# A change to a kernel

A Trainium2 kernel in raw Bass. Each change is traced through the code before it is run; then its result is given, and at the end why.

## The inputs

From the reference program:

~~~python
kernel_name = 'mk_decoder_postln_d4_seqx_r8_cb5e9e'
~~~

The reference program's inputs, by name, type and shape:

~~~text
x: float32 [32, 128, 128]
ctx_768: float32 [32, 77, 96]
mask_BxS_bf1: bool [32, 128]
mask_BxS2_bf1: bool [32, 77]
L0_attn_W_Q: float32 [32, 128, 32]
L0_attn_W_K: float32 [32, 128, 32]
L0_attn_W_V: float32 [256, 128, 1]
L0_attn_W_O: float32 [256, 1, 128]
L0_attn_b_Q: float32 [32, 32]
L0_attn_b_K: float32 [32, 32]
L0_attn_b_V: float32 [256, 1]
L0_attn_virtual_k: float32 [16, 32, 32]
L0_attn_virtual_v: float32 [16, 256, 1]
L0_xattn_Wq: float32 [128, 512]
L0_xattn_Wk: float32 [96, 512]
L0_xattn_Wv: float32 [96, 512]
L0_xattn_Wo: float32 [512, 128]
L0_xattn_bo: float32 [128]
L0_ffn_norm_scale: float32 [128]
L0_ffn_gate_w: float32 [128, 8]
L0_ffn_gate_b: float32 [8]
L0_ffn_mlp1_w: float32 [8, 128, 512]
L0_ffn_mlp1_b: float32 [8, 512]
L0_ffn_mlp2_w: float32 [8, 256, 128]
L0_ffn_mlp2_b: float32 [8, 128]
L1_attn_Wq: float32 [128, 128]
L1_attn_bq: float32 [128]
L1_attn_Wk: float32 [128, 128]
L1_attn_bk: float32 [128]
L1_attn_Wv: float32 [128, 128]
L1_attn_bv: float32 [128]
L1_attn_Wo: float32 [128, 128]
L1_attn_bo: float32 [128]
L1_xattn_w_q: float32 [128, 128]
L1_xattn_b_q: float32 [128]
L1_xattn_w_k: float32 [96, 128]
L1_xattn_b_k: float32 [128]
L1_xattn_w_v: float32 [96, 128]
L1_xattn_b_v: float32 [128]
L1_xattn_w_o: float32 [128, 128]
L1_xattn_b_o: float32 [128]
L1_ffn_router_w: float32 [128, 8]
L1_ffn_w1: float32 [8, 128, 128]
L1_ffn_w2: float32 [8, 128, 128]
L1_ffn_shared_gate_up: float32 [128, 256]
L1_ffn_shared_down: float32 [128, 128]
L1_ffn_shared_gate_w: float32 [128, 1]
L2_attn_Wq: float32 [128, 1024]
L2_attn_Wk: float32 [128, 1024]
L2_attn_Wv: float32 [128, 1024]
L2_attn_Wg: float32 [128, 1024]
L2_attn_bg: float32 [1024]
L2_attn_Wo: float32 [1024, 128]
L2_attn_ln1_w: float32 [128]
L2_attn_ln1_b: float32 [128]
L2_attn_ln2_w: float32 [128]
L2_attn_ln2_b: float32 [128]
L2_attn_W1: float32 [128, 512]
L2_attn_b1: float32 [512]
L2_attn_W2: float32 [512, 128]
L2_attn_b2: float32 [128]
L2_xattn_Wq: float32 [128, 128]
L2_xattn_Wk: float32 [96, 128]
L2_xattn_Wv: float32 [96, 128]
L2_xattn_W_film_in: float32 [128, 256]
L2_xattn_b_film_in: float32 [256]
L2_xattn_W_film_out: float32 [128, 256]
L2_xattn_b_film_out: float32 [256]
L2_xattn_g_norm_in: float32 [128]
L2_xattn_b_norm_in: float32 [128]
L2_xattn_g_norm_out: float32 [128]
L2_xattn_b_norm_out: float32 [128]
L2_xattn_g_ffn: float32 [128]
L2_xattn_b_ffn: float32 [128]
L2_xattn_W1: float32 [128, 512]
L2_xattn_b1: float32 [512]
L2_xattn_W2: float32 [512, 128]
L2_xattn_b2: float32 [128]
L2_xattn_log_dt: float32 [128]
L2_xattn_A_re: float32 [128, 64]
L2_xattn_A_im: float32 [128, 64]
L2_xattn_C_re: float32 [128, 64]
L2_xattn_C_im: float32 [128, 64]
L2_xattn_D_skip: float32 [128]
L2_xattn_mod_gate: float32 []
L2_ffn_Wg: float32 [128, 8]
L2_ffn_W1: float32 [8, 128, 512]
L2_ffn_b1: float32 [8, 512]
L2_ffn_W2: float32 [8, 512, 128]
L2_ffn_b2: float32 [8, 128]
L3_attn_Wq: float32 [128, 128]
L3_attn_bq: float32 [128]
L3_attn_Wk: float32 [128, 128]
L3_attn_bk: float32 [128]
L3_attn_Wv: float32 [128, 128]
L3_attn_bv: float32 [128]
L3_xattn_Wq: float32 [128, 128]
L3_xattn_bq: float32 [128]
L3_xattn_Wk: float32 [128, 96]
L3_xattn_bk: float32 [128]
L3_xattn_Wv: float32 [128, 96]
L3_xattn_bv: float32 [128]
L3_xattn_Wo: float32 [128, 128]
L3_xattn_bo: float32 [128]
L3_ffn_scale: float32 [128]
L3_ffn_centroids: float32 [8, 128]
L3_ffn_up_w: float32 [8, 128, 512]
L3_ffn_down_w: float32 [8, 256, 128]
~~~

## The kernel

This version passes the check below. Parts that the changes do not touch are left out, as marked.

~~~python
import math
from collections import namedtuple
from contextlib import ExitStack, contextmanager
import concourse.bass as bass
from concourse import mybir
ACT = mybir.ActivationFunctionType
ALU = mybir.AluOpType
AXX = mybir.AxisListType.X
F32 = mybir.dt.float32
U8 = mybir.dt.uint8
BF16 = mybir.dt.bfloat16
B_ALL = 32
P = 128
NB = 8
# ... lines 15 to 22 left out
def sublayer(nc, names):
    with ExitStack() as ctx:
# ... lines 25 to 33 left out
        for v in nums[1:] + [None]:
            if v is None or v != prev + 1:
                nc.gpsimd.sem_clear(range(first, prev + 1))
# ... lines 37 to 54 left out
def dve_ln_apply(nc, dve, E, s, k, src, dst, scale=None, shift=None):
# ... lines 56 to 70 left out
def dve_layernorm(nc, dve, E, s, k, src, dst, scale=None, shift=None):
# ... lines 72 to 75 left out
def act_layernorm(nc, act, E, s, k):
    act.wait_ge(s.ln_var, k + 1)
    nc.scalar.activation(E.ln_std[k % 8][:], E.ln_mv[k % 8][:, :, 1], ACT.Sqrt,
                         bias=E.eps5[:]).then_inc(s.ln_std, 1)
def act_rstd(nc, act, E, s, k):
    act.wait_ge(s.ln_var, k + 1)
    nc.scalar.activation(E.ln_std[k % 8][:], E.ln_mv[k % 8][:, :, 1], ACT.Ln, bias=E.eps5[:]).then_inc(s.ln_std, 1)
# ... lines 83 to 104 left out
    E.x_all = t("x_res", [P, B_ALL, P]); E.ctx_all = t("ctx_T", [DC, B_ALL, L])
    E.vmask_all = t("vmask8", [P, B_ALL, L], U8); E.tmask_all = t("tmask8", [P, B_ALL], U8)
    E.act_warm = t("act_warm", [P, 1])
    E.ln_stats = [t(f"ln_stats{i}", [P, GB, 6]) for i in range(8)]
    E.ln_mv = [t(f"ln_mv{i}", [P, GB, 2]) for i in range(8)]
    E.ln_std = [t(f"ln_std{i}", [P, GB]) for i in range(8)]
    E.ln_rstd = [t(f"ln_rstd{i}", [P, GB]) for i in range(8)]
    E.ps = ctx.enter_context(nc.psum_tensor("banks", [P, 8, 512], F32))
    def scratch(c):
        return lambda n, s: c.enter_context(nc.sbuf_tensor(f"{n}_{nc.next_id()}", s, F32))
    E.scratch = scratch
def l0_attn(nc, E):
    W, PS = E.w, E.ps
    NB = B_ALL
    H, D, DV, VK = 32, 32, 8, 16
    K = P + VK
    BV = H * 32
    SHIFT = [p if p % 16 >= 8 else p + 8 for p in range(32)]
    NJ = H * D // P
# ... lines 124 to 132 left out
    FIRST = ["X", "K0", "Q0", "V", "K1", "Q1", "K2", "Q2", "K3", "Q3"]
    def due(n):
        return [(item, n // NPR + 1) for item in TAKE[n % NPR]] if n // NPR + 1 < NP else []
    with sublayer(nc, "cst vkc one xt_ps xt kq_ps raw flip0 flip1 cosm sinm rot v_ps v s_ps mx sub_a sub ex pt_ps pt z_ps shuf lnz rz zt o_ps res" + LN) as (s, ctx):
# ... lines 137 to 152 left out
        place = {item: k for k, item in enumerate(order)}
# ... lines 154 to 175 left out
        with nc.Block() as block:
# ... lines 177 to 279 left out
            def _(act):
                nc.scalar.preload_act_table_set(EXP_LN)
                def take(item, p):
# ... lines 283 to 298 left out
                    bias = W.bq if a else W.bk
                    for jj in range(2):
                        ins = nc.scalar.activation(RAW[:, q % 2, a, jj, :], bank[:, jj * PTOK:(jj + 1) * PTOK], ACT.Identity,
                                                   bias=bias[:, 2 * r + jj:2 * r + jj + 1])
# ... lines 303 to 355 left out
            def _(dve):
# ... lines 357 to 394 left out
                def spread(m):
                    dve.wait_ge(s.z_ps, 2 * m + 2)
                    nc.vector.stream_shuffle(RZ[:, m % 2], z_of(m), SHIFT).then_inc(s.shuf, 1)
# ... lines 398 to 425 left out
def l0_xattn(nc, E, prefetch=()):
    W, PS = E.w, E.ps
    H, D = 8, 64
    NJ = H * D // P
# ... lines 430 to 433 left out
    with sublayer(nc, "xt_ps xt u_ps ua ud vz pz rb s_ps mx sub ex sm rz nm pt_ps pt zt_ps zt o_ps res w_ld" + LN) as (s, ctx):
# ... lines 435 to 449 left out
        def done(eng, u):
            if u % 2 == 0:
                eng.wait_ge(s.ua, u // 2 + 1)
            else:
                eng.wait_ge(s.ud, u // 2 + 1)
        with nc.Block() as block:
            @block.sync
            def _(sp):
                for dst, src in prefetch:
                    sp.dma_start(dst, src).then_inc(s.w_ld, 16)
                if prefetch:
                    sp.wait_ge(s.w_ld, 16 * len(prefetch))
# ... lines 462 to 605 left out
def moe(nc, E, kind, prefetch=(), store=None):
    W, PS = E.w, E.ps
    NB = B_ALL
# ... lines 609 to 615 left out
    NPAIR = NG // 2
# ... lines 617 to 628 left out
        gp, k = divmod(u, S)
# ... lines 630 to 641 left out
    place = {item: k for k, item in enumerate(order)}
    with sublayer(nc, "rm_stats rm_var rm_m2 rm_ms rm_std rm_rstd tn two xt_ps xt cn cn_ps cn_row lg_ps lg lgz m8 m8m rep sel sub ex "
# ... lines 644 to 679 left out
        with nc.Block() as block:
            @block.tensor
            def _(pe):
# ... lines 683 to 738 left out
                def down(u):
# ... lines 740 to 752 left out
                    if kind == "silu":
                        w2 = [W.sd[:] if e == NE else W.w2[:, e, :]]
                    else:
                        w2 = [W.w2[:, e, j, :] for j in range(hb)]
# ... lines 757 to 769 left out
                def bias(gp):
                    for g in (2 * gp, 2 * gp + 1):
                        pe.wait_ge(s.wtT, g + 1)
                        side_free(pe, f"B{g}")
                        for b in range(GB):
                            ins = nc.tensor.matmul(side(f"B{g}")[:, b * P:(b + 1) * P], WTT[:, g % 2, b * P:(b + 1) * P], W.b2, start=True, stop=True)
                        ins.then_inc(s.b2_ps, 1)
# ... lines 777 to 793 left out
            def _(sp):
                for dst, part in prefetch:
                    sp.dma_start(dst, part).then_inc(s.w_ld, 16)
                if prefetch:
                    sp.wait_ge(s.w_ld, 16 * len(prefetch))
# ... lines 799 to 807 left out
            def _(act):
                def root(gp):
                    act.wait_ge(s.rm_ms, gp + 1)
                    nc.scalar.activation(std[:, gp % 2], ms[:, gp % 2], ACT.Ln, bias=eps[:]).then_inc(s.rm_std, 1)
# ... lines 812 to 834 left out
                def final_root(gp):
                    act.wait_ge(s.f_var, gp + 1)
                    nc.scalar.activation(FLV[:], FMV[:, :, 1], ACT.Ln, bias=E.eps5[:]).then_inc(s.f_ln, 1)
# ... lines 838 to 869 left out
                for u, (e, g) in enumerate(units):
                    if u >= 2 and kind in ("gelu", "silu"):
                        act.wait_ge(s.y_ps, u - 1)
                    if kind == "gelu":
                        for j in range(4):
                            act.wait_ge(s.h_ps, first[u] + j + 1)
                            ins = nc.scalar.activation(HT[:, u % 2, j, :], PS[:, (first[u] + j) % 4, :], ACT.Gelu,
                                                       bias=W.b1[:, e, j:j + 1]).then_inc(s.act_done, 1)
# ... lines 878 to 970 left out
            def _(dve):
# ... lines 972 to 1118 left out
                if kind == "gated":
                    nc.vector.memset(HALF[:], -0.5)
                    nc.vector.tensor_tensor(CN[:], W.gw, W.gw, ALU.mult).then_inc(s.cn, 1)
                if kind == "swiglu":
                    nc.vector.tensor_copy(b1p[:], W.b1[:, :, 0, :])
                    nc.vector.tensor_scalar(b1lin[:], W.b1[:, :, 1, :], 1.0, None, ALU.add).then_inc(s.b1, 1)
                    dve.wait_ge(s.b1, 1)
# ... lines 1126 to 1172 left out
                dve.wait_ge(s.f_rs, NPAIR)
# ... lines 1174 to 1179 left out
SORTED = 8 * ROWS + 8 * P
ROW = 132
RESULTS = 2 * ROWS + (2 * B_ALL + 8) * P
def routed(nc, E, kind, rows, results, prefetch=(), store=None):
    W, PS = E.w, E.ps
    NB = B_ALL
# ... lines 1186 to 1188 left out
    NPAIR = NB // PB
    rms = kind in ("swiglu", "gated")
    K = 1 if kind == "gated" else 2
    NT = K * NB + NE - 1
    hb = {"swiglu": 2, "gelu": 4, "gated": 2}[kind]
    UP = 4 * P
    B1 = 4 if K == 2 else 0
    FIRST = UP + B1
# ... lines 1197 to 1200 left out
    LD, WB, ST, HELD = 8, 4, 4, 8
# ... lines 1202 to 1204 left out
    with sublayer(nc, "rm_stats rm_var rm_m2 rm_ms rm_std rm_rstd src xt_ps xt cn cn_ps cn_row lg_ps lg m8 m8m rep sel sub ex selx den rden wt "
# ... lines 1206 to 1221 left out
        BASE = sb("BASE", [P, NPAIR + 1, NE]); POS = sb("POS", [P, PB, NE]); IND = sb("IND", [P, PB, NE])
# ... lines 1223 to 1225 left out
        GE = sb("GE", [P, NT, NE]); GS = sb("GS", [P, NT, NE]); EJ = sb("EJ", [P, NT]); RW = sb("RW", [P, NT])
        LIM = sb("LIM", [P, NT]); AWAY = sb("AWAY", [P, NT]); DUMP = sb("DUMP", [P, NT])
        EJI = typed("EJI", [P, NT], mybir.dt.int32); RWI = typed("RWI", [P, NT], mybir.dt.int32)
        XR = sb("XR", [P, LD, ROW]); WR = sb("WR", [P, WB, STAGED]); XC = sb("XC", [P, 2, P]); HT = sb("HT", [P, 2, hb, P])
        T1 = sb("T1", [P, 2, 2, P]); T2 = sb("T2", [P, 2, 2, P]); T3 = sb("T3", [P, 2, 2, P])
        Y = sb("Y", [P, ST, P]); DST = typed("DST", [P, ST], mybir.dt.uint32)
        FST = sb("FST", [P, 2, GB, 6]); FMV = sb("FMV", [P, 2, GB, 2]); FLV = sb("FLV", [P, 2, GB]); FRS = sb("FRS", [P, 2, GB]); FNM = sb("FNM", [P, 2, GB])
        loads = (s.ld0, s.ld1, s.ld2, s.ld3, s.ld4, s.ld5, s.ld6, s.ld7)
        fetched = (s.g0, s.g1, s.g2, s.g3, s.g4, s.g5, s.g6, s.g7)
        stored = E.stored
        def rows_of(g):
            return slice(g * GB, (g + 1) * GB)
        def turn_bank(g):
            return PS[:, g % 2, :]
        def logit_bank(gp):
            return PS[:, 2 + gp % 2, 0:PB * NE]
# ... lines 1242 to 1249 left out
        def held(eng, table, j, top):
            n = min(HELD, NT - j)
            regs = [eng.alloc_register(f"held{nc.next_id()}") for _ in range(n)]
            eng.load(regs, table[0:1, j:j + n])
            return [eng.snap(r, donate=True, min_val=0, max_val=top) for r in regs]
        def expert(e, part):
            return W.wall.rearrange("p e n -> p (e n)")[:, bass.ds(e * STAGED + part[0], part[1] - part[0])]
        def staged(eng, j):
            for who, sem in (("act", s.copy_act), ("pool", s.copy_pool), ("dve", s.copy_dve)):
                if who in copies:
                    eng.wait_ge(sem, j + 1)
        with nc.Block() as block:
            @block.tensor
            def _(pe):
# ... lines 1264 to 1289 left out
                def spread(gp):
                    pe.wait_ge(s.wt, gp + 1)
                    for g in (2 * gp, 2 * gp + 1):
                        if g >= 1:
                            pe.wait_ge(s.wtt, g)
                        for b in range(GB):
                            ins = nc.tensor.transpose(PS[0:NE, 6, b * P:(b + 1) * P], WT[:, gp % 2, (g % 2) * GB + b, :], E.ident)
                        ins.then_inc(s.wt_ps, 1)
                def bias(gp):
                    for g in (2 * gp, 2 * gp + 1):
                        pe.wait_ge(s.wtt, g + 1)
                        if g >= 1:
                            pe.wait_ge(s.base, g)
                        for b in range(GB):
                            ins = nc.tensor.matmul(PS[:, 7, b * P:(b + 1) * P], WTT[:, g % 2, b * P:(b + 1) * P], W.b2, start=True, stop=True)
                        ins.then_inc(s.b2_ps, 1)
# ... lines 1306 to 1334 left out
                pe.wait_ge(s.const, 2)
                for gp in range(NPAIR):
                    if gp + 1 < NPAIR:
                        turn(gp + 1)
# ... lines 1339 to 1347 stand in the diff
                for j in range(NT + 2):
                    if j < NT:
                        turn_rows(j)
                    if 1 <= j <= NT:
                        up(j - 1)
                    if j >= 2:
                        down(j - 2)
            @block.sync
            def _(sp):
                for dst, part in prefetch:
                    sp.dma_start(dst, part).then_inc(s.w_ld, 16)
                sp.wait_ge(s.tab, 1)
                at = held(nc.sync, RWI, 0, SORTED - P)
                sp.wait_ge(E.moved, 16 * K * NB)
                for j in range(NT):
                    if j >= LD:
                        sp.wait_ge(s.t_ps, j - LD + 1)
                        sp.wait_ge(s.dst, j - LD + 1)
                        if K == 2:
                            sp.wait_ge(s.y_sb, j - LD + 1)
                    sp.dma_start(XR[:, j % LD, :], rows[bass.ds(at[j % HELD], P), :]).then_inc(loads[j % LD], 16)
                    if (j + 1) % HELD == 0 and j + 1 < NT:
                        at = held(nc.sync, RWI, j + 1, SORTED - P)
                for o in range(ST):
                    sp.wait_ge(stored[o], 16 * len(range(o, NT, ST)))
                took = results[0:K * ROWS].rearrange("(k p t) d -> p k (t d)", k=K, p=P)
                for g in range(NG):
                    sp.dma_start(G[:, g], took[:, :, g * GT:(g + 1) * GT]).then_inc(fetched[g], 16)
                if prefetch:
                    sp.wait_ge(s.w_ld, 16 * len(prefetch))
                if store is not None:
                    for g in range(NG):
# ... lines 1380 to 1383 left out
            def _(act):
                def root(gp):
                    act.wait_ge(s.rm_ms, gp + 1)
                    nc.scalar.activation(std[:, gp % 2], ms[:, gp % 2], ACT.Ln, bias=eps[:]).then_inc(s.rm_std, 1)
# ... lines 1388 to 1416 left out
                def columns_of_weights(gp):
                    for g in (2 * gp, 2 * gp + 1):
                        act.wait_ge(s.wt_ps, g + 1)
                        if g >= 2:
                            act.wait_ge(s.b2_ps, g - 1)
                        nc.scalar.copy(WTT[:, g % 2, :], PS[0:NE, 6, :]).then_inc(s.wtt, 1)
# ... lines 1423 to 1432 left out
                def bend(j):
# ... lines 1434 to 1438 left out
                    elif kind == "gelu":
                        if j >= 2:
                            act.wait_ge(s.y_ps, j - 1)
                        for c in range(4):
                            act.wait_ge(s.h_ps, 2 * j + 1 + c // 2)
                            ins = nc.scalar.activation(HT[:, j % 2, c, :], up_bank(j, c // 2)[:, (c % 2) * P:(c % 2 + 1) * P], ACT.Gelu,
                                                       bias=WR[:, j % WB, UP + c:UP + c + 1])
                        ins.then_inc(s.hid, 1)
                    else:
                        act.wait_ge(s.h_clip, 2 * j + 1)
                        if j >= 2:
                            act.wait_ge(s.hid, j - 1)
                        nc.scalar.activation(T2[:, j % 2], T1[:, j % 2], ACT.Silu, scale=SLOPE).then_inc(s.h_act, 1)
                def rows_out(j):
                    act.wait_ge(s.y_ps, j + 1)
                    if j >= ST:
                        act.wait_ge(stored[j % ST], 16 * (j // ST))
                    nc.scalar.activation(Y[:, j % ST, :], down_bank(j), ACT.Identity, scale=XR[:, j % LD, P + 1:P + 2]).then_inc(s.y_sb, 1)
                def final_root(g):
                    act.wait_ge(s.f_var, g + 1)
                    nc.scalar.activation(FLV[:, g % 2], FMV[:, g % 2, :, 1], ACT.Ln, bias=E.eps5[:]).then_inc(s.f_ln, 1)
                    act.wait_ge(s.f_ln, g + 1)
                    nc.scalar.activation(FRS[:, g % 2], FLV[:, g % 2], ACT.Exp, scale=-0.5).then_inc(s.f_rs, 1)
                def final_apply(g):
                    act.wait_ge(s.f_nm, g + 1)
                    for b in range(GB):
                        x = E.x[:, g * GB + b, :]
                        ins = nc.scalar.activation(x, x, ACT.Identity, bias=FNM[:, g % 2, b:b + 1], scale=FRS[:, g % 2, b:b + 1])
# ... lines 1467 to 1472 left out
                for gp in range(NPAIR):
                    if gp + 1 < NPAIR:
                        if rms:
                            root(gp + 1)
                        source(gp + 1)
                    if K == 2:
# ... lines 1479 to 1486 stand in the diff
                for j in range(NT + 2):
                    if "act" in copies and j < NT:
                        if j % HELD == 0:
                            es = held(nc.scalar, EJI, j, NE - 1)
                        stage(j, es[j % HELD])
                    if rms and j < NT:
                        columns(j)
                    if 1 <= j <= NT:
# ... lines 1495 to 1504 left out
            def _(pool):
                def move(gp):
# ... lines 1507 to 1512 left out
                    for i in range(PB):
                        t = gp * PB + i
                        for k in range(K):
                            nc.gpsimd.indirect_dma_start(out=rows, out_offset=bass.IndirectOffsetOnAxis(ap=IDX[:, k, t:t + 1], axis=0),
                                                         in_=SRC[:, t, k, :], in_offset=None,
                                                         bounds_check=SORTED - 1, oob_is_err=False).then_inc(E.moved, 16)
# ... lines 1519 to 1523 left out
                def send(j):
                    pool.wait_ge(s.dst, j + 1)
                    pool.wait_ge(s.y_sb, j + 1)
                    nc.gpsimd.indirect_dma_start(out=results, out_offset=bass.IndirectOffsetOnAxis(ap=DST[:, j % ST:j % ST + 1], axis=0),
                                                 in_=Y[:, j % ST, :], in_offset=None,
                                                 bounds_check=RESULTS - 1, oob_is_err=False).then_inc(stored[j % ST], 16)
# ... lines 1530 to 1547 left out
            def _(dve):
# ... lines 1549 to 1646 left out
                def table():
                    dve.wait_ge(s.total, NPAIR)
                    nc.vector.tensor_tensor(CNT[:], BASE[:, NPAIR, :], E.ebase, ALU.subtract).then_inc(s.cnt, 1)
# ... lines 1650 to 1663 left out
                    nc.vector.tensor_tensor(GS[:], GE[:], bc(STEP[:].unsqueeze(1), [P, NT, NE]), ALU.mult).then_inc(s.gs, 1)
# ... lines 1665 to 1670 left out
                    nc.vector.scalar_tensor_tensor(RW[:], E.tileno[:, 0:NT], float(P), RW[:], ALU.mult, ALU.add).then_inc(s.row, 1)
# ... lines 1672 to 1675 left out
                def padding():
# ... lines 1677 to 1685 left out
                    nc.vector.tensor_tensor(GS[:], GE[:], bc(DIFF[:].unsqueeze(1), [P, NT, NE]), ALU.mult).then_inc(s.gd, 1)
# ... lines 1687 to 1689 left out
                    nc.vector.scalar_tensor_tensor(LIM[:], E.tileno[:, 0:NT], -float(P), LIM[:], ALU.mult, ALU.add).then_inc(s.lim1, 1)
                    dve.wait_ge(s.lim1, 1)
                    nc.vector.tensor_scalar(LIM[:], LIM[:], VEND[:, 0:1], E.part[:, 0:1], ALU.add, ALU.is_le).then_inc(s.lim, 1)
                    dve.wait_ge(s.lim, 1)
                    nc.vector.tensor_scalar(AWAY[:], LIM[:], FAR, None, ALU.mult).then_inc(s.far, 1)
                def destination(j):
                    dve.wait_ge(loads[j % LD], 16 * (j // LD + 1))
                    if j >= ST:
                        dve.wait_ge(stored[j % ST], 16 * (j // ST))
                    nc.vector.tensor_scalar(DST[:, j % ST:j % ST + 1], XR[:, j % LD, P:P + 1], AWAY[:, j:j + 1], DUMP[:, j:j + 1],
                                            ALU.add, ALU.min).then_inc(s.dst, 1)
                def columns(j):
                    dve.wait_ge(s.t_ps, j + 1)
                    if j >= 2:
                        dve.wait_ge(s.h_ps, 2 * (j - 1))
                    nc.vector.tensor_copy(XC[:, j % 2, :], turned(j)).then_inc(s.xs, 1)
# ... lines 1706 to 1710 left out
                def clip(j):
                    b1 = WR[:, j % WB, UP:FIRST]
# ... lines 1713 to 1720 left out
                    for c in range(2):
                        ins = nc.vector.tensor_scalar(T3[:, j % 2, c, :], up_bank(j, 1)[:, c * P:(c + 1) * P], b1[:, 2 + c:3 + c], 8.0, ALU.add, ALU.min)
# ... lines 1723 to 1730 left out
                                                T1[:, j % 2].rearrange("p c q -> p (c q)"), ALU.mult).then_inc(s.hid, 1)
                    else:
                        dve.wait_ge(s.h_clip, 2 * j + 2)
                        nc.vector.scalar_tensor_tensor(HT[:, j % 2], T3[:, j % 2], -6.0, T2[:, j % 2], ALU.max, ALU.mult).then_inc(s.hid, 1)
                def rows_out(j):
                    dve.wait_ge(s.y_ps, j + 1)
                    if j >= ST:
                        dve.wait_ge(stored[j % ST], 16 * (j // ST))
                    if K == 2:
                        nc.vector.tensor_scalar(Y[:, j % ST, :], down_bank(j), XR[:, j % LD, P + 1:P + 2], None, ALU.mult).then_inc(s.y_sb, 1)
                    else:
                        nc.vector.tensor_copy(Y[:, j % ST, :], down_bank(j)).then_inc(s.y_sb, 1)
                def combine(g):
                    if K == 1:
                        dve.wait_ge(fetched[g], 16)
# ... lines 1746 to 1768 left out
                if kind == "gated":
                    nc.vector.memset(HALF[:], -0.5)
                    nc.vector.tensor_tensor(CN[:], W.gw, W.gw, ALU.mult).then_inc(s.cn, 1)
# ... lines 1772 to 1778 left out
                nc.vector.tensor_scalar(DUMP[:], E.tileno[:, 0:NT], float(P), E.part[:, 0:1], ALU.mult, ALU.add).then_inc(s.const, 1)
# ... lines 1780 to 1805 left out
                for j in range(NT + 3):
# ... lines 1807 to 1813 left out
                    if 1 <= j <= NT:
# ... lines 1815 to 1817 left out
                        if kind != "gelu":
                            gate(j - 1)
                    if j >= 2 and j - 2 < NT and kind != "swiglu":
                        rows_out(j - 2)
                for g in range(NG + 1):
                    if g < NG:
                        combine(g)
                        final_stats(g)
                    if g >= 1:
                        final_shift(g - 1)
        for h in (E.moved, *E.stored):
# ... lines 1829 to 1835 stand in the diff
    H, D = 16, 8
    NG = B_ALL // GB
    KW = P + 1
    NW = P + H
    with sublayer(nc, "xt_ps xt q_ps k_ps v_ps mq rq kb mk eq ek qf kf v one kv_ps ks kvd n_ps den rz zn zt_ps zt o_ps rb res nb" + LN) as (s, ctx):
# ... lines 1841 to 1848 left out
        with nc.Block() as block:
# ... lines 1850 to 1915 left out
            def _(act):
                nc.scalar.preload_act_table_set(EXP_LN)
                act.wait_ge(s.nb, 1)
                for i in range(-1, NG + 2):
# ... lines 1920 to 1931 left out
                    if g < NG:
# ... lines 1933 to 1935 left out
                        nc.scalar.activation(EQ[:, g % 2, :], bank_q, ACT.Relu, scale=-1.0, bias=NB_Q[:]).then_inc(s.mq, 1)
                        if g >= 2:
                            act.wait_ge(s.n_ps, g - 1)
                        nc.scalar.activation(QF[:, g % 2, :], bank_q, ACT.Relu, bias=W.bq).then_inc(s.rq, 1)
# ... lines 1940 to 2023 left out
def xattn16(nc, E, prefetch=()):
    W, PS = E.w, E.ps
    NB = B_ALL
# ... lines 2027 to 2032 left out
    with sublayer(nc, "xt_ps xt k_ps k kd v_ps v one q_ps q s_ps mx sub ex sm rz nm pt_ps pt z_ps zt o_ps rb res w_ld" + LN) as (s, ctx):
# ... lines 2034 to 2046 left out
        place = {item: k for k, item in enumerate(order)}
# ... lines 2048 to 2061 left out
        with nc.Block() as block:
# ... lines 2063 to 2137 left out
            def _(act):
                nc.scalar.preload_act_table_set(EXP_LN)
                def unit(g, u):
# ... lines 2141 to 2146 left out
                    elif u == 1:
# ... lines 2148 to 2150 left out
                        nc.scalar.activation(KT[:, g % 2].rearrange("p b l -> p (b l)"), bank[:, 0:CG], ACT.Identity, bias=W.bk).then_inc(s.k, 1)
                    elif u == 3:
# ... lines 2153 to 2155 left out
                        nc.scalar.activation(QT[:, g % 2, :], bank, ACT.Identity, bias=W.bq).then_inc(s.q, 1)
# ... lines 2157 to 2201 left out
            def _(sp):
                for dst, src in prefetch:
                    sp.dma_start(dst, src).then_inc(s.w_ld, 16)
                if prefetch:
                    sp.wait_ge(s.w_ld, 16 * len(prefetch))
# ... lines 2207 to 2254 left out
def l3_xattn(nc, E, **kw): xattn16(nc, E, **kw)
def gla(nc, E):
    W, PS = E.w, E.ps
    NG = B_ALL // GB
    D, C, NJ = 64, 64, 8
# ... lines 2260 to 2273 left out
    with sublayer(nc, "pair st var lnv rs nm xn xt gb u eg lg lm sq1 sq2 c1 c2 ss1 ss2 ssm lss rn n1 n2 va exs kqd rt dece dec t1 t2 qdt at s1 "
                      "o1 ot res") as (s, ctx):
        sb = E.scratch(ctx)
        ST = sb("ST", [P, GB, 6]); MV = sb("MV", [P, GB, 2]); LV = sb("LV", [P, GB]); RS = sb("RS", [P, GB]); NM = sb("NM", [P, GB])
# ... lines 2278 to 2284 left out
        def rows(k):
# ... lines 2286 to 2293 left out
        def ready(eng, u):
            eng.wait_ge(s.pair, POS[u] + 1)
        def freed(eng, n, t):
            if n == "X":
                eng.wait_ge(s.xt, t + 1)
            elif n == "G":
                eng.wait_ge(s.gb, t + 1)
            elif n == "K1":
                eng.wait_ge(s.c1, t + 1)
            elif n == "K2":
                eng.wait_ge(s.c2, t + 1)
            elif n == "V":
                eng.wait_ge(s.va, t + 1)
            elif n == "T1":
                eng.wait_ge(s.t1, t + 1)
            elif n == "T2":
                eng.wait_ge(s.t2, t + 1)
            elif n == "ES":
                eng.wait_ge(s.exs, t + 1)
            elif n == "DF":
                eng.wait_ge(s.dece, t + 1)
            elif n == "SC":
                eng.wait_ge(s.at, t + 1)
            elif n == "QS":
                eng.wait_ge(s.qdt, t + 1)
                eng.wait_ge(s.s1, t + 1)
            elif n == "O":
                eng.wait_ge(s.ot, t + 1)
            else:
                eng.wait_ge(s.res, t + 1)
        with nc.Block() as block:
# ... lines 2325 to 2405 left out
            def _(act):
                nc.scalar.preload_act_table_set(EXP_LN)
                for n, t in ORDER:
# ... lines 2409 to 2411 left out
                    if n == "ap":
                        act.wait_ge(s.var, t + 1)
                        nc.scalar.activation(LV[:], MV[:, :, 1], ACT.Ln, bias=E.eps5[:]).then_inc(s.lnv, 1)
# ... lines 2415 to 2422 left out
                    elif n == "X":
# ... lines 2424 to 2426 left out
                        nc.scalar.activation(XT[:, p], pr[:, 0:GT], ACT.Identity, bias=W.ln1b, scale=W.ln1w).then_inc(s.xt, 1)
# ... lines 2428 to 2455 left out
                    elif n == "l":
                        act.wait_ge(s.eg, t + 1)
                        nc.scalar.activation(LA[:, p], LA[:, p], ACT.Ln, bias=E.one[:]).then_inc(s.lg, 1)
# ... lines 2459 to 2461 left out
                    elif n == "r":
# ... lines 2463 to 2465 left out
                        nc.scalar.activation(RN[:, p], SS[:, p], ACT.Exp, scale=-0.5, bias=E.ln2_20[:]).then_inc(s.rn, 1)
# ... lines 2467 to 2585 left out
def l2_tail(nc, E, A, M, u_dram, fo_dram):
# ... lines 2587 to 2601 left out
    place = {u: k for k, u in enumerate(units)}
    def bank(n, t):
        return PS[:, 4 + place[n, t] % 4, :]
    with sublayer(nc, "st_a var_a ln_a rs_a nm_a xn st_o var_o ln_o rs_o nm_o ex_ st_i var_i ln_i rs_i nm_i xi "
# ... lines 2606 to 2608 left out
        ST = sb("ST", [P, 3, 2, GB, 6]); MV = sb("MV", [P, 3, 2, GB, 2]); LV = sb("LV", [P, 3, 2, GB])
        RS = sb("RS", [P, 3, 2, GB]); NM = sb("NM", [P, 3, 2, GB])
# ... lines 2611 to 2625 left out
        def freed(eng, n, t):
            if n == "TX":
                eng.wait_ge(s.xt, t + 1)
            elif n == "TE":
                eng.wait_ge(s.xe, t + 1)
            elif n == "K":
                eng.wait_ge(s.k, t + 1)
            elif n == "V":
                eng.wait_ge(s.v, t + 1)
            elif n == "Q":
                eng.wait_ge(s.q, t + 1)
            elif n == "H":
                eng.wait_ge(s.hid, t + 1)
            elif n == "Y":
                eng.wait_ge(s.res, t + 1)
            elif n == "A":
                eng.wait_ge(s.at, t + 1)
            elif n == "C":
                eng.wait_ge(s.ct, t + 1)
            else:
                eng.wait_ge(s.fc, t + 1)
        with nc.Block() as block:
# ... lines 2648 to 2734 left out
            def _(act):
                def root(kind, g):
                    c, _, var, lnv, rs, _ = ln[kind]
                    act.wait_ge(var, g + 1)
                    nc.scalar.activation(LV[:, c, g % 2], MV[:, c, g % 2, :, 1], ACT.Ln, bias=E.eps5[:]).then_inc(lnv, 1)
# ... lines 2740 to 2747 left out
                for i in range(-3, NG + 1):
                    if 0 <= i + 2 < NG:
# ... lines 2750 to 2753 left out
                        nc.scalar.activation(XT[:], bank("TX", g), ACT.Identity, bias=A.ln2b, scale=A.ln2w).then_inc(s.xt, 1)
                        for j in range(NH):
# ... lines 2756 to 2758 left out
                            nc.scalar.activation(HT[:, j, :], bank("H", NH * g + j), ACT.Gelu, bias=A.fb1[:, j:j + 1]).then_inc(s.hid, 1)
# ... lines 2760 to 2936 left out
def s4d_kernel(nc, E, k_dram, prefetch=()):
    W, PS = E.w, E.ps
    NA, NJ = 8, 16
    NT = NJ + 2 * NA
    HD = P // 2
    DB = 512 // NJ
    with sublayer(nc, "dt dta ph0 ph kk kr r1 r2 rc er era si q1 q2 q3 q4 q5 q6 sin1 exp1 prod pq z m1 m2 g0 g k_ps ks0 ks1 zero k_st w_ld") as (s, ctx):
# ... lines 2944 to 2952 left out
        with nc.Block() as block:
# ... lines 2954 to 2991 left out
            def _(dve):
# ... lines 2993 to 3054 left out
                def factors(h):
# ... lines 3056 to 3062 left out
                    v.tensor_tensor(G[:, h], PH[:, h, :, NJ + NA:NT], bc(QC[:, at].unsqueeze(2), part), ALU.mult).then_inc(s.m2, 1)
# ... lines 3064 to 3080 left out
            def _(sp):
# ... lines 3082 to 3085 left out
                sp.wait_ge(s.w_ld, 16 * len(prefetch))
# ... lines 3087 to 3089 left out
def s4d_conv(nc, E, k_dram, u_dram, prefetch):
# ... lines 3091 to 3094 left out
    with sublayer(nc, "u0 u1 u2 u3 t0 t1 t2 ur_ps ur yt_ps yt y_ps y w_ld") as (s, ctx):
# ... lines 3096 to 3106 left out
        with nc.Block() as block:
            @block.sync
            def _(sp):
# ... lines 3110 to 3120 left out
                sp.wait_ge(s.w_ld, 16 * len(prefetch))
# ... lines 3122 to 3162 left out
def l2_close(nc, E, fo_dram, prefetch):
# ... lines 3164 to 3167 left out
    place = {u: k for k, u in enumerate(units)}
# ... lines 3169 to 3172 left out
    with sublayer(nc, "in0 in1 in2 fb m1 m2 st_a var_a ln_a rs_a nm_a xn tx xt h_ps hid y_ps rb xb res st_o var_o ln_o rs_o nm_o po g1 g2 "
# ... lines 3174 to 3177 left out
        ST = sb("ST", [P, 3, GB, 6]); MV = sb("MV", [P, 3, GB, 2]); LV = sb("LV", [P, 3, GB]); RS = sb("RS", [P, 3, GB]); NM = sb("NM", [P, 3, GB])
# ... lines 3179 to 3181 left out
        with nc.Block() as block:
            @block.sync
            def _(sp):
# ... lines 3185 to 3190 left out
                sp.wait_ge(s.w_ld, 16 * len(prefetch))
# ... lines 3192 to 3219 left out
            def _(act):
                def root(c, g, var, lnv, rs):
                    act.wait_ge(var, g + 1)
                    nc.scalar.activation(LV[:, c], MV[:, c, :, 1], ACT.Ln, bias=E.eps5[:]).then_inc(lnv, 1)
                    act.wait_ge(lnv, g + 1)
                    nc.scalar.activation(RS[:, c], LV[:, c], ACT.Exp, scale=-0.5).then_inc(rs, 1)
                for i in range(NG + 3):
# ... lines 3227 to 3237 left out
                    if i < NG:
# ... lines 3239 to 3247 left out
                        nc.scalar.activation(XT[:], bank("TX", g), ACT.Identity, bias=W.ln2b, scale=W.ln2w).then_inc(s.xt, 1)
                        for j in range(NH):
# ... lines 3250 to 3252 left out
                            nc.scalar.activation(HT[:, j, :], bank("H", NH * g + j), ACT.Gelu, bias=W.fb1[:, j:j + 1]).then_inc(s.hid, 1)
# ... lines 3254 to 3339 left out
def l3_attn(nc, E):
# ... lines 3341 to 3343 left out
    with sublayer(nc, "xt_ps xt q_ps q k_ps k v_ps v one s_ps mx sub ex pt_ps pt z_ps rz res" + LN) as (s, ctx):
# ... lines 3345 to 3349 left out
        with nc.Block() as block:
# ... lines 3351 to 3404 left out
            def _(act):
                nc.scalar.preload_act_table_set(EXP_LN)
                for i in range(-1, NG + 2):
# ... lines 3408 to 3419 left out
                    if g < NG:
# ... lines 3421 to 3423 left out
                        nc.scalar.activation(QT[:, g % 2, :], bank_q, ACT.Identity, bias=W.bq).then_inc(s.q, 1)
                        act.wait_ge(s.k_ps, g + 1)
                        nc.scalar.activation(KT[:, g % 2, :], bank_k, ACT.Identity, bias=W.bk).then_inc(s.k, 1)
# ... lines 3427 to 3472 left out
REGION = 14212
# ... lines 3474 to 3492 left out
def decoder(nc, dram, out):
    with ExitStack() as top:
        E = Environment()
        E.weights = {}
        alloc_common(nc, top, E)
        E.moved = top.enter_context(nc.semaphore("moved"))
        E.stored = [top.enter_context(nc.semaphore(f"stored{o}")) for o in range(4)]
        scratch_dram = lambda n, shape: nc.dram_tensor(n, shape, F32, kind="Internal").ap()
        k_dram = scratch_dram("s4d_k_dram", [P, 2 * P])
        u_dram = scratch_dram("s4d_u_dram", [P, B_ALL, P])
        fo_dram = scratch_dram("film_dram", [P, B_ALL, 2 * P])
        sorted_rows = scratch_dram("sorted_rows", [SORTED, ROW])
        expert_results = scratch_dram("expert_results", [RESULTS, P])
        region = top.enter_context(nc.sbuf_tensor("weight_region", [P, REGION], F32))
# ... lines 3507 to 3511 left out
        def place(layers, at, end=REGION, own=None, own_keys=()):
            todo = []
            for layer in layers:
                w = {}
                for key, ap in dram.items():
                    if not key.startswith(layer + "__"):
                        continue
                    shape = list(ap.shape)
                    if key[len(layer) + 2:] in own_keys:
                        t = own.enter_context(nc.sbuf_tensor("sb_" + key, shape, F32))[:]
                    else:
                        t = region[0:shape[0], at:at + sized(ap)]
                        if len(shape) == 3:
                            t = t.rearrange("p (a b) -> p a b", a=shape[1])
                        elif len(shape) == 4:
                            t = t.rearrange("p (a b c) -> p a b c", a=shape[1], b=shape[2])
                        at += sized(ap)
                    w[key[len(layer) + 2:]] = t
                    todo.append((t, ap))
                E.weights[layer] = namedtuple("Weights", w)(**w)
            assert at <= end, (layers, at)
            return todo
# ... lines 3534 to 3542 left out
        E.ident, E.ones_row, E.eps5, E.eps6, E.one = c["ident"], c["ones_row"], c["eps5"], c["eps6"], c["one"]
        E.ln2_20, E.headmask, E.flip, E.mask4 = c["ln2_20"], c["headmask"], c["flip"], c["mask4"]
        E.before, E.ebase, E.tileno, E.part, E.rowno = c["before"], c["ebase"], c["tileno"], c["part"], c["rowno"]
        c, later = consts(top, "a_")
        E.blockmask = c["blockmask"]
        E.gla_sum, E.gla_after, E.gla_upto, E.gla_tril = c["gla_sum"], c["gla_after"], c["gla_upto"], c["gla_tril"]
        def run(layer, fn, **kw):
            E.w = E.weights[layer]
            fn(nc, E, **kw)
# ... lines 3552 to 3579 left out
        def chunks(name, *stages):
            with ExitStack() as bufs:
                E.r = bufs.enter_context(nc.sbuf_tensor("r_" + name, [P, NB, P], F32))
                E.xt = bufs.enter_context(nc.sbuf_tensor("xt_" + name, [P, NB * P], F32))
                for i in range(PASSES):
                    at = chunk(i)
                    for layer, fn, kw in stages:
                        run(layer, fn, **kw(i))
            whole()
        block_of = lambda a, n: a[n * ZROWS:(n + 1) * ZROWS].rearrange("(p q) d -> p (q d)", q=8)
        clean = [(block_of(sorted_rows, n), block_of(dram["zeros"], 0)) for n in range(SORTED // ZROWS)]
        nothing = lambda i: {}
        chunks("a", ("l0_xattn", l0_xattn, lambda i: {"prefetch": (list(l1_cross) if i == 0 else []) + clean[i::PASSES]}))
        run("l0_ffn", l0_ffn)
        run("l1_attn", l1_attn)
        run("l1_xattn", l1_xattn, prefetch=place(["l2_attn"], 0, RESID) + place(["l1_ffn"], RESID, 10253) + place(["l2_mix"], 11908))
        run("l1_ffn", l1_ffn)
        E.r_all = region[:, RESID:RESID + B_ALL * P].rearrange("p (b d) -> p b d", b=B_ALL)
        run("l2_attn", gla)
        l2_tail(nc, E, E.weights["l2_attn"], E.weights["l2_mix"], u_dram, fo_dram)
        E.y_all = region[:, REGION - B_ALL * P:REGION].rearrange("p (b d) -> p b d", b=B_ALL)
# ... lines 3601 to 3607 stand in the diff
def layout(i):
    import numpy as np
    col = lambda v: v.reshape(-1, 1)
    row = lambda v: v.reshape(1, -1)
    rep = lambda v: np.broadcast_to(v.reshape(1, -1), (P, v.size))
    split = lambda w: w.reshape(w.shape[0] // P, P, w.shape[1]).transpose(1, 0, 2)
    esplit = lambda w: w.reshape(w.shape[0], w.shape[1] // P, P, w.shape[2]).transpose(2, 0, 1, 3)
    d = {}
    def put(layer, **arrays):
        for k, a in arrays.items():
            d[f"{layer}__{k}"] = a
    g = lambda n: i["L0_attn_" + n]
    l0 = {}
    for n in "QK":
        l0["w" + n.lower()] = g("W_" + n).transpose(1, 0, 2).reshape(P, 1024)
        l0["b" + n.lower()] = g("b_" + n).reshape(8, P).T
# ... lines 3624 to 3638 left out
    put("l0_ffn", scale=col(g("norm_scale")), gw=g("gate_w"), gb=rep(g("gate_b")),
        w1=g("mlp1_w").reshape(8, P, 256, 2).transpose(1, 0, 3, 2), b1=g("mlp1_b").reshape(8, 2, P, 2).transpose(2, 0, 3, 1),
        w2=esplit(g("mlp2_w")), b2=g("mlp2_b"))
# ... lines 3642 to 3644 left out
    put("l1_xattn", wq=g("w_q"), wk=g("w_k"), wv=g("w_v"), wo=g("w_o"), bq=col(g("b_q")), bk=col(g("b_k")), bv=rep(g("b_v")), bo=rep(g("b_o")))
    g = lambda n: i["L1_ffn_" + n]
    put("l1_ffn", gw=np.concatenate([g("router_w"), g("shared_gate_w")], 1), w1=g("w1").transpose(1, 0, 2), w2=g("w2").transpose(1, 0, 2),
        sgu=g("shared_gate_up"), sd=g("shared_down"))
    g = lambda n: i["L2_attn_" + n]
    halves = lambda w: w.reshape(-1, 8, 2, 64).transpose(0, 2, 1, 3).reshape(-1, 1024)
    put("l2_attn", wq=halves(g("Wq")), wk=halves(g("Wk")), wv=halves(g("Wv")), wg=halves(g("Wg")), bg=rep(halves(g("bg"))), wo=split(g("Wo")),
        ln1w=col(g("ln1_w")), ln1b=col(g("ln1_b")),
        ln2w=col(g("ln2_w")), ln2b=col(g("ln2_b")), fw1=g("W1"), fb1=g("b1").reshape(4, P).T, fw2=split(g("W2")), fb2=rep(g("b2")))
    g = lambda n: i["L2_xattn_" + n]
    put("l2_mix", wq=g("Wq"), wk=g("Wk"), wv=g("Wv"), wf=np.concatenate([g("W_film_in"), g("W_film_out")], 1),
        bf=rep(np.concatenate([g("b_film_in"), g("b_film_out")])), gin=rep(g("g_norm_in")), bin=rep(g("b_norm_in")),
        mg=np.broadcast_to(g("mod_gate").reshape(1, 1), (P, 1)))
    twice = lambda w: np.tile(w.T, (2, 1))
    put("s4d", log_dt=rep(g("log_dt")), a_re=twice(g("A_re")), a_im=twice(g("A_im")), c_re=twice(g("C_re")), c_im=twice(g("C_im")), dskip=row(g("D_skip")))
# ... lines 3660 to 3666 stand in the diff
    put("l3_xattn", wq=g("Wq").T, wk=g("Wk").T, wv=g("Wv").T, wo=g("Wo").T, bq=col(g("bq")), bk=col(g("bk")), bv=rep(g("bv")), bo=rep(g("bo")))
    g = lambda n: i["L3_ffn_" + n]
    put("l3_ffn", scale=col(g("scale")), gw=g("centroids").T,
        wall=np.concatenate([g("up_w").transpose(1, 0, 2), esplit(g("down_w")).reshape(P, 8, 2 * P)], 2))
    d["x"] = i["x"].transpose(1, 0, 2)
    d["ctxT"] = i["ctx_768"].transpose(2, 0, 1)
    d["vmask"] = np.broadcast_to(i["mask_BxS2_bf1"].view(np.uint8)[None], (P, B_ALL, L))
    d["tmask"] = i["mask_BxS_bf1"].view(np.uint8).T
    d["zeros"] = np.zeros((ZROWS, ROW), np.float32)
    return {k: np.ascontiguousarray(a) for k, a in d.items()} | shape_constants()
def shape_constants():
    import numpy as np
    f = np.float32
    p, q = np.arange(P)[:, None], np.arange(P)[None]
    full = lambda v: np.full((P, 1), v, f)
    c = {"c_ident": np.eye(P, dtype=f), "c_ones_row": np.ones((1, P), f), "c_eps5": full(1e-5), "c_eps6": full(1e-6),
# ... lines 3683 to 3720 left out
~~~

## The check

Each version is built for the chip and then run in the instruction-level simulator with its race detector on. The run must end, and the outputs must be finite and agree with the reference within bounds. A version can fail by a data race, a semaphore race, a deadlock, NaN or inf, wrong values, a read of memory that it has not written, or a refusal by the build. The simulator fills memory that was never written with NaN and refuses most reads of bytes that still belong to an earlier tile. The race detector takes semaphore waits and drains, with what follows from them, as order. Queue order serves between TensorE's matmuls and transposes, except in the row-tile case below; on another engine it does not order a compute instruction's write after an earlier compute instruction's read, whatever the distance. It also counts as data races, when nothing orders them, two engines on one PSUM bank and 32-partition quadrant, reads included; two matmuls from different row tiles of one tiling mode into one bank and quadrant; and two Pool instructions in which different Q7 cores both read or both write the same 16 partitions, the cores being counted from each operand's start partition. A wait on an engine's compute instruction covers its earlier compute instructions. Most reads of SBUF or PSUM bytes last written under another tensor's name are refused, padding included.

## Change 1, to the kernel above

~~~diff
--- before.py
+++ after.py
@@ -1339,9 +1339,12 @@
                     ranks(gp)
                     if gp + 1 < NPAIR:
                         logits(gp + 1)
-                    if K == 2:
-                        spread(gp)
-                        bias(gp)
+                    if K == 2 and gp:
+                        spread(gp - 1)
+                        bias(gp - 1)
+                if K == 2:
+                    spread(NPAIR - 1)
+                    bias(NPAIR - 1)
                 pe.wait_ge(s.total, NPAIR)
                 if K == 2:
                     pe.wait_ge(s.base, NG)
@@ -1479,8 +1482,10 @@
                         soften(gp)
                     if gp + 1 < NPAIR:
                         take(gp + 1)
-                    if K == 2:
-                        columns_of_weights(gp)
+                    if K == 2 and gp:
+                        columns_of_weights(gp - 1)
+                if K == 2:
+                    columns_of_weights(NPAIR - 1)
                 act_table(nc, E, ACT.Gelu if kind == "gelu" else ACT.Silu)
                 if "act" in copies:
                     act.wait_ge(s.tab, 1)
@@ -1829,7 +1834,7 @@
             nc.gpsimd.sem_clear(range(h.num, h.num + 1))
 def l0_ffn(nc, E, **kw): moe(nc, E, "swiglu", **kw)
 def l1_ffn(nc, E, **kw): moe(nc, E, "silu", **kw)
-def l2_ffn(nc, E, **kw): moe(nc, E, "gelu", **kw)
+def l2_ffn(nc, E, **kw): routed(nc, E, "gelu", **kw)
 def l3_ffn(nc, E, **kw): routed(nc, E, "gated", **kw)
 def l1_attn(nc, E):
     W, PS = E.w, E.ps
@@ -3601,7 +3606,7 @@
         close, experts = place(["l2_ffw"], 0), place(["l2_ffn"], FFW, REGION - B_ALL * P)
         s4d_conv(nc, E, k_dram, u_dram, close)
         run("l2_ffw", l2_close, fo_dram=fo_dram, prefetch=experts)
-        run("l2_ffn", l2_ffn, prefetch=place(["l3_attn", "l3_xattn"], REGION - B_ALL * P))
+        run("l2_ffn", l2_ffn, rows=sorted_rows, results=expert_results, prefetch=place(["l3_attn", "l3_xattn"], REGION - B_ALL * P))
         run("l3_attn", l3_attn)
         run("l3_xattn", l3_xattn, prefetch=place(["l3_ffn"], 0, 10542))
         run("l3_ffn", l3_ffn, store=out, rows=sorted_rows, results=expert_results)
@@ -3660,7 +3665,9 @@
     put("l2_ffw", ln2w=col(g("g_ffn")), ln2b=col(g("b_ffn")), gout=rep(g("g_norm_out")), bout=rep(g("b_norm_out")),
         fw1=g("W1"), fb1=g("b1").reshape(4, P).T, fw2=split(g("W2")), fb2=rep(g("b2")))
     g = lambda n: i["L2_ffn_" + n]
-    put("l2_ffn", gw=g("Wg"), w1=g("W1").transpose(1, 0, 2), b1=g("b1").reshape(8, 4, P).transpose(2, 0, 1), w2=esplit(g("W2")), b2=g("b2"))
+    put("l2_ffn", gw=g("Wg"),
+        b2=g("b2"),
+        wall=np.concatenate([g("W1").transpose(1, 0, 2), g("b1").reshape(8, 4, P).transpose(2, 0, 1), esplit(g("W2")).reshape(P, 8, 4 * P)], 2))
     g = lambda n: i["L3_attn_" + n]
     put("l3_attn", wq=g("Wq").T, wk=g("Wk").T, wv=g("Wv").T, bq=col(g("bq")), bk=col(g("bk")), bv=rep(g("bv")))
     g = lambda n: i["L3_xattn_" + n]
~~~

### Trace

1. The hunks in order.
 - PE router loop in `routed`: `spread`/`bias` move from `gp` to `gp - 1`, with a tail call for `NPAIR - 1`. They touch PSUM banks 6 and 7 and `wt`, `wtt`, `wt_ps`, `b2_ps`, `base`.
 - ACT router loop: `columns_of_weights` gets the same lag, with a tail before `act_table`. It reads bank 6 and writes `WTT`.
 - `l2_ffn` goes from `moe` to `routed(..., "gelu")`, so K=2, hb=4, NT=71.
 - The call passes `rows=sorted_rows, results=expert_results`.
 - Layout: `w1`, `b1`, `w2` are packed into one `wall`; `gw` and `b2` stay.

2. PE lag, first trips. At gp=0: turn(1), ranks(0), logits(1), no spread. At gp=1: turn(2), ranks(1), logits(2), spread(0), bias(0). spread(0) waits `wt >= 1`. Its g=0 half needs nothing more and raises `wt_ps` to 1. Its g=1 half waits `wtt >= 1`, because bank 6 must first be copied out. ACT at gp=1 runs source(2), soften(1), take(2), columns_of_weights(0). Its g=0 copy waits `wt_ps >= 1` and raises `wtt` to 1; PE then raises `wt_ps` to 2, and ACT raises `wtt` to 2. bias(0) waits `wtt` 1, and for g=1 `wtt` 2 and `base` 1. PE and ACT stay in step.

3. A middle trip, gp=5, touches pair 4, so g=8 and 9. spread: `wt >= 5`, then `wtt >= 8` and `wtt >= 9`. ACT: `wt_ps >= 9` and `b2_ps >= 7` for g=8, `wt_ps >= 10` and `b2_ps >= 8` for g=9. bias(3) supplied `b2_ps` = 8 in the previous trip. `WTT[:, g % 2]` is therefore overwritten only after the bias matmuls that read it. The tail calls cover pair NPAIR-1 once on both engines, and every pair is treated exactly once.

4. Can PE and ACT close a cycle across iterations? PE's spread(gp-1) follows logits(gp+1), whose inputs come from ACT's take of gp+1, and that precedes columns_of_weights(gp-1) on ACT. Nothing printed makes ACT's soften(gp) need bias(gp-1). No PE/ACT cycle appears.

5. What of DVE? It raises `base` after reading bank 7, and PE's bias(g) waits `base >= g`. If DVE consumed bias(gp) before choosing for gp+1, PE's ranks(gp+1) would stand in front of spread(gp) and both would stop. If DVE consumes pair gp-1 in trip gp, the lag fits. The DVE router loop, lines 1780 to 1805, is left out and the diff leaves it alone. No printed line shows the bad order, so this stays a risk.

6. `WT[:, gp % 2]` has two slots. Spread(gp-2) is issued in trip gp-1, so a `wt_ps` guard of 2(gp-1) on DVE's write for gp could be met in time. The writing line is left out.

7. Banks after the router: `up` and `down` reuse PSUM. PE waits `total >= NPAIR` and, for K=2, `base >= NG`. `base` = NG follows `b2_ps` = NG, and that follows `wtt` = NG, so banks 6 and 7 have been read by then. This closes.

8. Packed weights. W1 transposed is [P, 8, 512], b1 is [P, 8, 4], and W2 through `esplit` is (P, 8, 4, 128), reshaped to [P, 8, 512]. Each expert has 512+4+512 = 1028 columns. The code has UP=512, B1=4, FIRST=516, and hb·P=512 follows. The Gelu bias reads `UP + c` for c 0..3, columns 512 to 515, which are b1. Total placed: 8·1028 + 8 + 128 = 8360 floats. Before: 8 + 4096 + 32 + 4096 + 128 = 8360. The assert on `end` is unaffected. The three-dimensional region view flattens cleanly in `expert`.

9. Gelu path, j=0: `act.wait_ge(s.h_ps, 1)` for c=0,1 and 2 for c=2,3; `hid` rises once. j=2 waits `y_ps >= 1` before HT slot 0 is rewritten. j=70 waits `h_ps` 141 and 142 and `y_ps` 69. rows_out on DVE runs since the kind is not swiglu. It reads `XR[..., P+1]`, and SP holds the reload until `y_sb >= j - 7`. `Y` and `DST` slots wait `stored[j % 4]` at 16·(j//4), with one DMA per slot and so no mixed increments.

10. DRAM ranges. SORTED is 8·ROWS + 8·P, room for ROWS per expert and 8·P rows behind them; two distinct choices per token put at most ROWS in one expert. RESULTS is 2·ROWS + 72·P, and NT=71 spill tiles fit. `took` reads 2·ROWS rows, one per token and choice. `clean` zeroes `sorted_rows` in l0_xattn, and SP waits on `w_ld` there, so padding is finite on first use.

11. Second use in l3_ffn: `sorted_rows` now keeps stale l2 rows. Could they reach a result? `destination` adds AWAY, FAR on rows past the limit, and takes the minimum with DUMP, so stale destinations go to the spill rows. Stale values are finite. SP waits `moved` at 16·2·32 = 1024 and each `stored` at its full count, and the loop over `(E.moved, *E.stored)` with `sem_clear` after the block resets them. l3 then starts at 0 and waits 512.

12. Prefetch: weights for l3_attn and l3_xattn go to `REGION - B_ALL * P`, above the experts, which end below that address. SP waits `w_ld` in `routed`. The destination is the same as in the moe call.

13. SBUF: WR is 4·1028·4 = 16448 bytes, XR 4224, HT 4096. The K-dependent SRC and G declarations and the resident constants are left out, so the total cannot be formed; a refusal is possible but not shown.

14. Weighing: packing, counts, DRAM reuse and the PE/ACT lag all close. The riskiest new access is the bank 6 and `WTT` reuse, closed by `pe.wait_ge(s.wtt, g)` and `act.wait_ge(s.b2_ps, g - 1)`. The remaining danger is a deadlock against the unseen DVE order, then space. The forecast is a pass.

Verdict before the run: it passes the check (chance of passing: 69 in 100).

### Result

The version failed with a semaphore race.

~~~text
SemaphoreRace: Pool (I-50761) drains, which waits for semaphore $100 moved to reach 1536, the software DGE's count for the DMAs it queued on it, but the semaphore is at 512 after being decremented or cleared without a dma_reset: on hardware Pool is still waiting (dma_reset the semaphore before clearing it).
~~~

## Trying a fix

The message says that a Pool drain waits for `moved` to reach 1536 while it stands at 512, after a clear without a dma_reset. The change runs `routed` twice. For gelu, `K * NB` is 64, so `move` queues 64 DMAs of 16 on `E.moved`: 1024. The loop over `(E.moved, *E.stored)` then clears it, but the software DGE's count stays. In `l3_ffn`, K is 1 and 32 DMAs add 512: the semaphore shows 512, the count 1536. Routing `l2_ffn` set this off. The four `stored` semaphores have the same fault, since `send` queues 71 DMAs on them before the clear. A repair can keep Pool's DMAs off a semaphore once it has been cleared without a `dma_reset`. Fresh semaphores for `l3_ffn`, with all ten cleared after it, so that no DMA is queued on one after its clear, leave every wait's value unchanged.

~~~diff
--- before.py
+++ after.py
@@ -1831,5 +1831,5 @@
                     if g >= 1:
                         final_shift(g - 1)
-        for h in (E.moved, *E.stored):
+        for h in (E.moved, *E.stored, *E.spent) if store is not None else ():
             nc.gpsimd.sem_clear(range(h.num, h.num + 1))
 def l0_ffn(nc, E, **kw): moe(nc, E, "swiglu", **kw)
@@ -3503,4 +3503,6 @@
         E.moved = top.enter_context(nc.semaphore("moved"))
         E.stored = [top.enter_context(nc.semaphore(f"stored{o}")) for o in range(4)]
+        last_moved = top.enter_context(nc.semaphore("last_moved"))
+        last_stored = [top.enter_context(nc.semaphore(f"last_stored{o}")) for o in range(4)]
         scratch_dram = lambda n, shape: nc.dram_tensor(n, shape, F32, kind="Internal").ap()
         k_dram = scratch_dram("s4d_k_dram", [P, 2 * P])
@@ -3610,4 +3612,6 @@
         run("l3_attn", l3_attn)
         run("l3_xattn", l3_xattn, prefetch=place(["l3_ffn"], 0, 10542))
+        E.spent = [E.moved, *E.stored]
+        E.moved, E.stored = last_moved, last_stored
         run("l3_ffn", l3_ffn, store=out, rows=sorted_rows, results=expert_results)
 def layout(i):
~~~

The gelu pass leaves `moved` at 1024, equal to its queued count, and the gated pass takes `last_moved` from 0 to 512, so neither drain finds a mismatch. `stored` is treated alike. Only the call with `store` clears, after its block, as the passing kernel did. Five more semaphores stay allocated, and the left-out names of `routed` hide the total, though the 256 on the core, of which some are reserved, should suffice. The earlier stop came in the last layer, but values at the end remain unchecked. Chance of passing: 83 in 100.

The patched version passed the check.

The run confirms that the patched version passes the check, but it was not run on a chip. The patch cures the fault: each `routed` call has its own semaphores, and no DMA is queued on one after its clear. It keeps the whole change and adds no wait. It gives up five more semaphores, and a third `routed` call would need another set. The final clear still has no `dma_reset`, as in the passing kernel; a second launch was not tested.

## Why change 1 failed

The deciding rule comes from the message: a semaphore on which the software DGE has queued DMAs needs a `dma_reset` before a clear if Pool queues more DMAs on it afterwards, or a later drain counts from the old total. In the kernel before the change the same bare clear stood after the only `routed` call, so no later DMA was queued on these semaphores after it.

The message says Pool would still be waiting on hardware, a hang; not run.

The trace in hindsight. Step 11 went wrong. It said the loop "resets them. l3 then starts at 0 and waits 512". That holds for the semaphore value and for the wait in `sp.wait_ge(E.moved, 16 * K * NB)`. It assumed without checking that the value is the only count kept for a DMA queued by Pool.

The printed code showed the signs: `E.moved` and `E.stored` are allocated once in `decoder`, are raised by `nc.gpsimd.indirect_dma_start`, and are cleared by a bare `sem_clear`. The change adds a `routed` call in front of the existing one, so DMAs are queued after that clear.

Step 14 was wrong to say that the counts "all close" and that the remaining danger was a deadlock against the unseen DVE order, then space. It named bank 6 and `WTT` as the riskiest access and never ranked the reused semaphores. The deadlock risk left open in step 5 and the space risk in step 13 are absent from the patched version, which keeps the same lag and the same tiles and passes the check. The count of 8360 floats stands.

Step 3 traced a trip that does not exist: `fetched` has eight entries for NG groups and a 512-column bank holds at most four 128-column blocks, so GB is 4, NG is 8 and NPAIR is 4, and gp ends at 3. The same ordering holds at gp=3, where the copies for g=4 and 5 wait for `b2_ps` 3 and 4, and bias(1) supplied 4 in the previous trip.

To carry over. When Pool queues DMAs on a semaphore that earlier Pool-issued DMAs have already used, as when a block runs a second time, add up their increments over all uses and look for any clear or decrement without a `dma_reset` between them. Waits that are right against the cleared value do not settle Pool's drain.
